# A change to a kernel

A Trainium2 kernel in raw Bass for eight cores. Each change is traced through the code before it is run; then its result is given, and at the end why.

## The inputs

The reference program's inputs, by name, type and shape, before any split over the cores:

~~~text
x: float32 [16, 64, 512]
ctx_4096: float32 [16, 64, 512]
mask_1x1xSxS2_bk0: bool [1, 1, 64, 64]
L0_ffn_weight: float32 [512, 512]
L0_ffn_bias: float32 [512]
L0_ffn_centroids: float32 [64, 512]
L0_ffn_assignments: int32 [512]
L1_xattn_Wq: float32 [512, 4096]
L1_xattn_Wk: float32 [512, 1024]
L1_xattn_Wv: float32 [512, 1024]
L1_xattn_Wo: float32 [4096, 512]
L1_xattn_q_norm_w: float32 [128]
L1_xattn_k_norm_w: float32 [128]
L1_ffn_W: float32 [512, 512]
L1_ffn_b: float32 [512]
L1_ffn_A: float32 [64, 512]
L1_ffn_B: float32 [512, 64]
L1_ffn_gate_w: float32 [4, 512]
L1_ffn_gate_b: float32 [4]
L2_xattn_Wq: float32 [512, 4096]
L2_xattn_Wk: float32 [512, 1024]
L2_xattn_Wv: float32 [512, 1024]
L2_xattn_Wo: float32 [4096, 512]
L2_ffn_W_gate: float32 [1376, 512]
L2_ffn_W_up: float32 [1376, 512]
L2_ffn_W_down: float32 [512, 1376]
L3_ffn_gate_w: int32 [512, 1792]
L3_ffn_gate_z: int32 [4, 1792]
L3_ffn_gate_s: float32 [4, 1792]
L3_ffn_up_w: int32 [512, 1792]
L3_ffn_up_z: int32 [4, 1792]
L3_ffn_up_s: float32 [4, 1792]
L3_ffn_down_w: int32 [1792, 512]
L3_ffn_down_z: int32 [14, 512]
L3_ffn_down_s: float32 [14, 512]
~~~

## The kernel

This version passes the check below. Parts that the changes do not touch are left out, as marked.

~~~python
from contextlib import ExitStack
import numpy as np
import concourse.bass as bass
from concourse import mybir
F32 = mybir.dt.float32
F32R = mybir.dt.float32r
BF16 = mybir.dt.bfloat16
I32 = mybir.dt.int32
U8 = mybir.dt.uint8
ALU = mybir.AluOpType
ACT = mybir.ActivationFunctionType
AX = mybir.AxisListType
P = 128
CORES = 8
B, C, N = 16, 64, 512
D = N
KT = D // P
T = B * C
NT = T // P
BATCHES = P // C
NC = 64
HG, HD, GROUPS = 4, 128, 8
FF = 1376
# ... lines 24 to 30 left out
PIECE = 2 * D
RAW, HIGH = 8, 3
# ... lines 33 to 35 left out
        last = pe.matmul(ps, m.xT[:, k, :], w[:, i * width:(i + 1) * width], start=(k == 0), stop=(k == KT - 1))
    return last
def split_product(pe, ps, x, w, start, stop):
    pe.matmul(ps, x[0], w[0], start=start, stop=False)
    pe.matmul(ps, x[0], w[1], start=False, stop=False)
    return pe.matmul(ps, x[1], w[0], start=False, stop=stop)
# ... lines 42 to 46 left out
        self.beside = lambda eng, g: None
        self.steps_scalar = self.steps_vector = self.steps_tensor = self.steps_gpsimd = lambda eng, *more: {}
        self.scalar_early = self.vector_early = nothing
class Order:
    def __init__(self, eng, sem):
        self.eng, self.sem, self.count = eng, sem, 0
    def link(self, ins):
        ins.then_inc(self.sem, 1)
        self.count += 1
        self.eng.wait_ge(self.sem, self.count)
def run(schedule, parts):
    for step, i in schedule:
        if step in parts:
            parts[step](i)
# ... lines 61 to 65 left out
    for _ in range(3):
# ... lines 67 to 91 left out
class Piece:
    def __init__(self, rows, cols, src, used):
        self.rows, self.cols, self.src, self.used = slice(0, rows), slice(0, cols), src, used
class Stream:
    def __init__(self, m):
        self.raw = [m.sb(f"weights_{i}", [P, PIECE]) for i in range(RAW)]
        self.loaded = [m.sem(f"weights_{i}_loaded") for i in range(RAW)]
        self.hi = [m.sb(f"weights_high_{i}", [P, PIECE], F32R) for i in range(HIGH)]
        self.lo = [m.sb(f"weights_low_{i}", [P, PIECE], F32R) for i in range(HIGH)]
# ... lines 101 to 112 stand in the diff
            if n in self.between:
                self.between[n](sp)
            if n >= RAW:
                sp.wait_ge(*self.order[n - RAW].used)
            sp.dma_start(self.raw[n % RAW][piece.rows, piece.cols], piece.src).then_inc(self.loaded[n % RAW], 16)
    def plain(self, pe, name):
        n = self.at[name]
        pe.wait_ge(self.loaded[n % RAW], 16 * (n // RAW + 1))
        return self.raw[n % RAW]
    def high(self, act, name):
        n, k = self.at[name], self.split_of[name]
        act.wait_ge(self.loaded[n % RAW], 16 * (n // RAW + 1))
        if k >= HIGH:
            act.wait_ge(*self.splits[k - HIGH][1])
        act.activation(self.hi[k % HIGH][:, :], self.raw[n % RAW][:, :], ACT.Copy).then_inc(self.s_high, 1)
    def low(self, ve, name):
# ... lines 129 to 134 stand in the diff
        return self.hi[k % HIGH], self.lo[k % HIGH]
class Memory:
    def __init__(self, nc, ctx, dram):
        self.nc, self.ctx, self.d = nc, ctx, dram
        self.scope = ctx
        self.ctxT_own = self.sb("ctx_turned_own", [P, KT, P])
        self.xn = self.sb("x_normed", [P, D])
        self.xT = self.sb("x_normed_turned", [P, KT, P])
        self.xh, self.xl = (self.sb(f"x_turned_{h}", [P, KT, P], F32R) for h in ("high", "low"))
# ... lines 144 to 147 left out
        self.half, self.tmp = self.sb("rsqrt_half", [P, 8]), self.sb("rsqrt_tmp", [P, 8])
        self.ones_row, self.ones_col = self.sb("ones_row", [1, P]), self.sb("ones_col", [P, 1])
        self.ps = [ctx.enter_context(nc.psum_tensor(f"bank{i}", [P, 512], F32)) for i in range(8)]
        self.s_const, self.s_ident, self.s_ones = self.sem("constants_loaded"), self.sem("ident_loaded"), self.sem("ones_ready")
        self.s_order = self.sem("vector_order")
        self.s_xn, self.s_turned, self.s_xT = self.sem("x_normed"), self.sem("x_turned"), self.sem("xT_ready")
        self.s_xh, self.s_xl = self.sem("x_turned_high"), self.sem("x_turned_low")
        self.s_x, self.s_half = self.sem("x_final"), self.sem("first_half_used")
        self.halves = 0
        self.x_own = self.sb("x_own", [P, D])
        self.stream = Stream(self)
# ... lines 159 to 163 left out
        self.group_sems = {h: self.sem(f"group_{h}") for h in (
            "q", "kv", "projected", "v_copied", "q_ready", "k_ready", "q_turned", "k_turned", "qT_copied", "kT_copied",
            "scores", "exp", "rtotal", "probs_gpsimd", "probs_vector", "probs_turned", "probT_copied", "heads", "heads_copied")}
    def sb(self, name, shape, dt=F32):
        return self.scope.enter_context(self.nc.sbuf_tensor(f"sb_{name}", shape, dt))
    def sem(self, name):
        return self.ctx.enter_context(self.nc.semaphore(name))
def keep_running(m, pe, bank, n):
    for _ in range(n):
# ... lines 173 to 177 left out
        last = pe.transpose(m.ps[bank][:, k * P:(k + 1) * P], m.xn[:, k * P:(k + 1) * P], m.ident[:, :])
    last.then_inc(m.s_turned, 1)
def keep_turned(m, act, layer, bank):
    act.wait_ge(m.s_turned, turned(layer))
    act.activation(m.xT[:, :, :], m.ps[bank][:, :].rearrange("p (k t) -> p k t", k=KT), ACT.Copy).then_inc(m.s_xT, 1)
# ... lines 183 to 185 left out
def context_and_clusters(m, beside, keys):
    ph = Phase()
# ... lines 188 to 228 left out
    s_rows = [m.sem(f"l0_rows_loaded_{u}") for u in range(2)]
    s_own = m.sem("l0_own_rows_loaded")
    s_x2, s_c2 = ([m.sem(f"l0_{h}_loaded_{u}") for u in range(BUFFERS)] for h in ("x", "ctx"))
    s_high, s_low = m.sem("l0_high_parts"), m.sem("l0_low_parts")
    s_iota = m.sem("c0_iota")
    s_xn, s_score, s_nb, s_exp = m.sem("l0_xn"), m.sem("l0_scores"), m.sem("l0_nbias"), m.sem("l0_exp")
    s_turn, s_pT, s_val = m.sem("l0_probT"), [m.sem(f"l0_probT_copied_{u}") for u in range(2)], m.sem("l0_out")
    s_onorm, s_oT = m.sem("l0_out_normed"), m.sem("l0_out_turned")
    s_xn2, s_x2t, s_x2T = m.sem("c0_xn"), m.sem("c0_xn_turned"), m.sem("c0_xT")
    s_sd, s_sdr, s_sdc = m.sem("c0_deviation"), m.sem("c0_deviation_row"), m.sem("c0_deviation_row_copied")
    s_dot, s_shift, s_cexp, s_hits = m.sem("c0_dots"), m.sem("c0_shifted"), m.sem("c0_exp"), m.sem("c0_hits")
    s_cnt, s_miss, s_nmiss, s_flag = m.sem("c0_count"), m.sem("c0_missing_ready"), m.sem("c0_missing_sum"), m.sem("c0_flag")
    s_densec = m.sem("c0_dense_copied")
    s_dense, s_chitb, s_col, s_qsel = m.sem("c0_dense"), m.sem("c0_hit_wide"), m.sem("c0_column"), m.sem("c0_row_hit")
    s_oown, s_order = m.sem("c0_owner_ready"), m.sem("l0_vector_order")
    def stream():
# ... lines 245 to 248 left out
    ph.stream = stream
# ... lines 250 to 257 left out
    def sync(sp):
# ... lines 259 to 269 left out
        sp.dma_start(owner[:, :], m.d["c0_owner"].to_broadcast([NC, D])).then_inc(m.s_const, 16)
        sp.dma_start(m.x_own[:, :], m.d["x"][0:P, :]).then_inc(s_own, 16)
    ph.sync = sync
# ... lines 273 to 286 left out
    first = [("norm", (0, 1)), ("split", 0), ("norm", (1, 1 + BATCHES))]
# ... lines 288 to 300 left out
    def gpsimd(pool):
        def split(i):
            u, w = i % 2, slot(i)
            pool.wait_ge(s_high, 2 * i + 1)
            pool.tensor_tensor(cs[u][second_half, :], c2[w][second_half, :], cs[u][second_half, :].bitcast(F32), ALU.subtract).then_inc(s_low, 1)
            pool.wait_ge(s_low, 2 * i + 1)
            pool.wait_ge(s_high, 2 * i + 2)
            pool.tensor_tensor(xs[1][u][:, :], x2[w][:, :], xs[0][u][:, :].bitcast(F32), ALU.subtract).then_inc(s_low, 1)
# ... lines 309 to 313 left out
    ph.gpsimd = gpsimd
    def scalar(act):
# ... lines 316 to 320 left out
        def split(i):
# ... lines 322 to 325 left out
            act.activation(cs[u][:, :], c2[w][:, :], ACT.Copy).then_inc(s_high, 1)
            act.wait_ge(s_xn, i + 1)
            act.activation(xs[0][u][:, :], x2[w][:, :], ACT.Copy).then_inc(s_high, 1)
        def scores(s):
# ... lines 330 to 333 left out
            at = s - start_of(t)
# ... lines 335 to 368 left out
    ph.scalar = scalar
    def vector(ve, after):
        order = Order(ve, s_order)
# ... lines 372 to 392 left out
        def split(i):
            w = slot(i)
            ve.tensor_scalar(x2[w][:, :], x2[w][:, :], mean_var[:, w, 0:1], rstd[:, w:w + 1], ALU.subtract, ALU.mult).then_inc(s_xn, 1)
        def scores(s):
# ... lines 397 to 427 left out
        def rows(t):
# ... lines 429 to 437 left out
        def dots(t):
# ... lines 439 to 441 left out
            ve.tensor_scalar(hits[min(t, 1)][r, :], tail_ps[r, 0:NC], dmx[r, 0:1], None, ALU.subtract).then_inc(s_shift, 1)
# ... lines 443 to 482 left out
    ph.vector = vector
    def tensor(pe):
        def scores(s):
# ... lines 486 to 582 left out
    ph.tensor = tensor
    return ph
def attention(m, rotary, n, layer, beside, keys=None):
    ph = Phase()
# ... lines 587 to 594 left out
    _, kv_ps, qT_ps, kT_ps, s_ps, pT_ps, o_ps, y_ps = m.ps
    q_ps = [y_ps if g == 1 else m.ps[0] for g in range(G)]
    S = lambda h: m.sem(f"{n}_{h}")
    base = GROUPS if rotary else 0
    A = lambda h: m.group_sems[h]
# ... lines 600 to 603 left out
    s_pt, s_pT, s_o, s_oc = A("probs_turned"), A("probT_copied"), A("heads"), A("heads_copied")
    s_tab = S("tables_loaded")
    if rotary:
# ... lines 607 to 614 left out
        s_th, s_mk, s_rot, s_k0, s_o0 = S("tanh"), S("masked"), S("q_products"), S("k_products"), S("heads_first_batch")
    else:
        sq = m.sb(f"{n}_squares", [P, HG + 2, HD])
        ss, rs = m.sb(f"{n}_mean_square", [P, HG + 2]), m.sb(f"{n}_rms", [P, HG + 2])
        nw, wqk = m.sb(f"{n}_norm_w", [P, 2]), m.sb(f"{n}_norm_w_product", [P, 1])
        kvT = m.sb(f"{n}_kvT", [P, KT, BATCHES, 2, C])
        s_wqk, s_nb, s_sq = S("norm_w_product"), S("nbias"), S("squares")
        s_kvT = S("kvT_ready")
# ... lines 623 to 628 stand in the diff
        schedule += [("q_first", 1), ("turn_q", 0), ("turn_k", 0), ("scores", 0), ("q", 1), ("use_q", 1), ("kv", 1), ("turn_p", 0),
                     ("high_first", 2), ("high_rest", 2), ("low_x", 0), ("low_first", 2), ("heads", 0), ("low_rest", 2)]
    else:
        schedule += [*queries(1), ("turn_q", 0), ("turn_k", 0), ("use_q", 1), ("scores", 0), ("high_first", 2), ("low_x", 0), ("low_first", 2),
                     ("kv", 1), ("turn_p", 0), ("high_rest", 2), ("heads", 0), ("low_rest", 2)]
    for g in range(1, G):
        schedule += [("turn_q", g), ("turn_k", g)]
        schedule += [("q_first", g + 1)] if g + 1 < G else []
        schedule += [("scores", g)]
        schedule += [("q", g + 1), ("use_q", g + 1)] if g + 1 < G else [("project", g - 1)]
        schedule += [("high_first", g + 2), ("low_first", g + 2)] if not rotary else []
        schedule += [("kv", g + 1)] if g + 1 < G else []
# ... lines 641 to 647 stand in the diff
        schedule += [("keys", 0)] if g + 3 == G else []
    schedule += [("keys_values", 0), ("project", G - 1)]
    def pieces(step, g):
        return {"q_first": [f"{n}_wq{g}_0"], "q": [f"{n}_wq{g}_1"], "kv": [] if rotary else [f"{n}_wkv{g}"],
                "project": [f"{n}_wo{g}_0", f"{n}_wo{g}_1"], "project_first": [f"{n}_wo{g}_0"], "project_rest": [f"{n}_wo{g}_1"]}.get(step, [])
    def early_stream(g0, g1):
        for g in range(g0, g1):
            m.stream.add(f"{n}_wkv{g}", P, PIECE, w_d[g][:, 2 * PIECE:3 * PIECE], (s_early, g + 1))
# ... lines 656 to 663 left out
    def early_keep(act, g0, g1, bank):
        act.wait_ge(s_early, g1)
        act.activation(kvs[:, g0:g1, :], m.ps[bank][:, 0:(g1 - g0) * KV].rearrange("p (g c) -> p g c", g=g1 - g0), ACT.Copy).then_inc(s_kept, 1)
    def early_kept(eng, g):
        eng.wait_ge(s_kept, KEPT[g])
    ph.early_stream, ph.early_products, ph.early_keep, ph.early_kept = early_stream, early_products, early_keep, early_kept
    def stream():
        for step, g in schedule:
            first, last = {"q_first": (0, None), "q": (PIECE, s_q), "kv": (2 * PIECE, s_kv), "project": (3 * PIECE, s_wo),
                           "project_first": (3 * PIECE, None), "project_rest": (4 * PIECE, s_wo)}.get(step, (0, None))
# ... lines 674 to 680 stand in the diff
    ph.schedule = schedule
    def sync(sp):
        if rotary:
            sp.dma_start(cosk[:, :], m.d["cosk"]).then_inc(s_tab, 16)
            sp.dma_start(sink[:, :], m.d["sink"]).then_inc(s_tab, 16)
            for b in range(BATCHES):
                sp.dma_start(mask_in[b * C:(b + 1) * C, :], m.d["mask"]).then_inc(s_tab, 16)
        else:
            sp.dma_start(nw[:, :], m.d[f"{n}_norm_w"]).then_inc(s_tab, 16)
    ph.sync = sync
    def scalar_first(act):
        act.wait_ge(m.s_const, 64)
# ... lines 693 to 698 stand in the diff
        def use_q(g):
            if rotary:
                pool.wait_ge(s_rot, g + 1)
                if g:
                    pool.wait_ge(s_qt, base + g)
                pool.tensor_tensor(qn[:, :, :], qa[:, :, :], qb[:, :, :], ALU.add).then_inc(s_qn, 1)
        def scores(g):
# ... lines 706 to 712 stand in the diff
            act.wait_ge(m.s_xT, turned(layer))
            for b in range(BATCHES):
                act.activation(kvT[:, :, b, 1, :], m.xT[:, :, b * C:(b + 1) * C], ACT.Copy).then_inc(s_kvT, 1)
        def highs(steps, g):
            for step in steps:
                if splits(step, g):
                    m.stream.high(act, *pieces(step, g))
        def use_q(g):
            if rotary:
                if g == 0:
                    act.wait_ge(m.s_xT, turned(layer))
                    act.activation(m.xh[:, :, :], m.xT[:, :, :], ACT.Copy).then_inc(m.s_xh, 1)
            else:
# ... lines 726 to 728 left out
                act.activation(sq[:, 0:HG, :], q_ps[g][:, :].rearrange("p (h d) -> p h d", h=HG), ACT.Square).then_inc(s_sq, 1)
                if g == 0:
                    act.activation(m.xh[:, :, :], m.xT[:, :, :], ACT.Copy).then_inc(m.s_xh, 1)
                    act.wait_ge(s_kvT, 2 * BATCHES)
                    act.activation(kvh[:, :, :, :, :], kvT[:, :, :, :, :], ACT.Copy).then_inc(m.s_xh, 1)
        def kv(g):
            if not rotary:
                act.wait_ge(s_kv, base + g + 1)
                src = kv_ps[:, :].rearrange("p (b w) -> p b w", b=2)
                act.activation(sq[:, HG:HG + 2, :], src[:, :, 0:HD], ACT.Square).then_inc(s_sq, 1)
                act.activation(v[:, g % 2, :, :], src[:, :, HD:KV], ACT.Copy).then_inc(s_v, 1)
        def turn_q(g):
# ... lines 741 to 743 left out
            act.activation(qT[:, :, :, :].rearrange("p b h r -> p h b r"), qT_ps[:, :].rearrange("p (h b r) -> p h b r", h=HG, b=BATCHES),
                           ACT.Copy).then_inc(s_qT, 1)
        def turn_k(g):
            act.wait_ge(s_kt, base + g + 1)
            if rotary:
                act.activation(kT[:, 0, :], kT_ps[:, 0:P], ACT.Copy).then_inc(s_kT, 1)
            else:
                act.wait_ge(s_wqk, 1)
                act.activation(kT[:, :, :], kT_ps[:, 0:2 * P].rearrange("p (b t) -> p b t", b=2), ACT.Copy, scale=wqk[:, 0:1]).then_inc(s_kT, 1)
        def scores(g):
# ... lines 754 to 762 left out
                for j in range(4):
                    last = act.activation(prob[:, j, :], s_ps[:, j * KEYS:(j + 1) * KEYS], ACT.Exp, bias=nb[:, j:j + 1], accum_out=tot[:, j:j + 1])
                last.then_inc(s_e, 1)
        def high_first(g):
# ... lines 767 to 779 stand in the diff
        keep_turned(m, act, layer + 1, 0)
    ph.scalar = scalar
    def vector_early(ve, order):
        ve.wait_ge(s_tab, 64)
        order.link(ve.tensor_copy(mask[:, :], mask_in[:, :]))
        order.link(ve.tensor_reduce(anyk[:, :], mask[:, :], AX.X, ALU.max))
        order.link(ve.tensor_scalar(none[:, :], anyk[:, :], -1.0, 1.0, ALU.mult, ALU.add))
        order.link(ve.tensor_scalar(mask[:, :], mask[:, :], none[:, 0:1], -1.0, ALU.max, ALU.add))
# ... lines 788 to 790 left out
    ph.vector_early = vector_early
    def vector(ve, order):
# ... lines 793 to 800 left out
        half = HD // 2
        low, high = slice(0, half), slice(half, HD)
        def use_q(g):
            if rotary:
                src = q_ps[g][:, :].rearrange("p (h d) -> p h d", h=HG)
# ... lines 806 to 811 left out
                ve.tensor_tensor(qb[:, :, high], src[:, :, low], wide(sinq, high), ALU.mult).then_inc(s_rot, 1)
        def kv(g):
            if rotary:
# ... lines 815 to 820 left out
                ve.tensor_tensor(kb[:, high], k[:, low], sink[:, high], ALU.mult).then_inc(s_k0, 1)
                ve.wait_ge(s_k0, g + 1)
                ve.tensor_tensor(kn[:, 0, :], ka[:, :], kb[:, :], ALU.add).then_inc(s_kn, 1)
            else:
# ... lines 825 to 831 left out
                ve.tensor_tensor(qn[:, :, :], q_ps[g][:, :].rearrange("p (h d) -> p h d", h=HG),
                                 rs[:, 0:HG].unsqueeze(2).broadcast_to([P, HG, HD]), ALU.mult).then_inc(s_qn, 1)
                ve.wait_ge(s_v, base + g + 1)
                ve.tensor_tensor(kn[:, :, :], kv_ps[:, :].rearrange("p (b w) -> p b w", b=2)[:, :, 0:HD],
                                 rs[:, HG:w].unsqueeze(2).broadcast_to([P, 2, HD]), ALU.mult).then_inc(s_kn, 1)
        def scores(g):
# ... lines 838 to 840 left out
            if rotary:
                ve.wait_ge(s_th, g + 1)
                ve.tensor_tensor(prob[:, :, :], prob[:, :, :], mask[:, :].unsqueeze(1).broadcast_to([P, 4, KEYS]), ALU.add).then_inc(s_mk, 1)
# ... lines 844 to 850 left out
            ve.reciprocal(rt[:, :], tot[:, :]).then_inc(s_rt, 1)
            ve.wait_ge(s_rt, base + g + 1)
            over_total(ve, slice(0, 2)).then_inc(s_pv, 1)
        def heads(g):
            ve.wait_ge(s_o, base + g + 1)
# ... lines 856 to 862 stand in the diff
                    m.stream.low(ve, *pieces(step, g))
        def low_x(_):
            ve.wait_ge(m.s_xh, 3 if rotary else 1)
            ve.tensor_tensor(m.xl[:, :, :], m.xT[:, :, :], m.xh[:, :, :].bitcast(F32), ALU.subtract).then_inc(m.s_xl, 1)
            if not rotary:
                ve.wait_ge(m.s_xh, 2)
                ve.tensor_tensor(kvl[:, :, :, :, :], kvT[:, :, :, :, :], kvh[:, :, :, :, :].bitcast(F32), ALU.subtract).then_inc(m.s_xl, 1)
        def low_first(g):
# ... lines 871 to 873 left out
        run(ph.schedule, dict(use_q=use_q, kv=kv, scores=scores, heads=heads, low_x=low_x, low_first=low_first, low_rest=low_rest,
                              **beside.steps_vector(ve, order)))
# ... lines 876 to 879 left out
    ph.vector = vector
    def tensor(pe):
        def queries_of(g, ks):
            if splits("q", g):
                hi, lo = m.stream.parts(pe, f"{n}_wq{g}_{ks[0] // 2}")
# ... lines 885 to 898 left out
        def kv(g):
# ... lines 900 to 904 left out
            else:
                pe.wait_ge(s_kvT, 2 * BATCHES)
            if splits("kv", g):
                hi, lo = m.stream.parts(pe, f"{n}_wkv{g}")
                pe.wait_ge(m.s_xl, 2)
                for b in range(BATCHES):
                    for k in range(KT):
                        rows = [z[:, k, b, :, :].rearrange("p s r -> p (s r)") for z in (kvh, kvl)]
# ... lines 913 to 917 left out
            for b in range(BATCHES):
                for k in range(KT):
                    rows = kvT[:, k, b, :, :].rearrange("p s r -> p (s r)")
                    last = pe.matmul(kv_ps[:, b * KV:(b + 1) * KV], rows, w[:, k * KV:(k + 1) * KV], start=(k == 0), stop=(k == KT - 1))
            last.then_inc(s_kv, 1)
        def turn_q(g):
# ... lines 924 to 929 left out
        def turn_k(g):
# ... lines 931 to 936 left out
        def scores(g):
# ... lines 938 to 941 left out
            for b in range(BATCHES):
                for hp in range(2):
                    at = hp * 2 + b if rotary else b * 2 + hp
# ... lines 945 to 947 left out
        def turn_p(g):
# ... lines 949 to 952 left out
            for j in range(2 if rotary else 4):
                src = prob[:, 2 * j:2 * j + 2, :].rearrange("p b k -> p (b k)") if rotary else prob[:, j, :]
                last = pe.transpose(pT_ps[:, j * P:(j + 1) * P], src, m.ident[:, :])
            last.then_inc(s_pt, 1)
        def heads(g):
# ... lines 958 to 962 left out
            if g:
                pe.wait_ge(s_oc, base + g)
            for b in range(BATCHES):
                r = slice(b * C, (b + 1) * C)
                lhs, rhs = (kvs[r, g, HD:KV], pT[r, 0:256]) if rotary else (v[:, g % 2, b, :], pT[:, b * 256:(b + 1) * 256])
                if rotary and b:
                    pe.wait_ge(s_o0, g + 1)
                last = pe.matmul(o_ps[:, b * 256:(b + 1) * 256], lhs, rhs, start=True, stop=True)
                if rotary and b == 0:
# ... lines 972 to 977 stand in the diff
                last = pe.matmul(y_ps[:, :], o[:, h, :, :].rearrange("p b r -> p (b r)"), w[:, c],
                                 start=(g == 0 and h == 0), stop=(g == G - 1 and h == HG - 1))
            return last
        def project_first(g):
            pe.wait_ge(s_oc, base + g + 1)
# ... lines 983 to 985 left out
        def project(g):
            project_first(g)
            project_rest(g)
        run(ph.schedule, dict(q_first=q_first, q=q, kv=kv, turn_q=turn_q, turn_k=turn_k, scores=scores, turn_p=turn_p, heads=heads,
                               project=project, project_first=project_first, project_rest=project_rest, **beside.steps_tensor(pe)))
# ... lines 991 to 993 left out
    ph.tensor = tensor
    return ph
def ranked_linear(m, after):
    ph = Phase()
    ag, bb, gb = m.sb("r1_a_gate", [P, KT, RG]), m.sb("r1_b", [MR + 1, D]), m.sb("r1_gate_b", [P, 4])
    sc, eq, cum, ex = (m.sb(f"r1_{n}", [P, 4]) for n in ("scores", "is_best", "taken", "exp"))
    best, nbest, total, top, weight = (m.sb(f"r1_{n}", [P, 1]) for n in ("best", "nbest", "total", "top", "weight"))
    ranked, rT = m.sb("r1_ranked", [P, MR]), m.sb("r1_rankedT", [MR + 1, P])
    hg_ps, y_ps, rT_ps = m.ps[1], m.ps[2], m.ps[3]
    S = lambda h: m.sem(f"r1_{h}")
    s_small, s_init, s_hg, s_nb, s_ex, s_rk, s_rT, s_rc, s_y, s_w = (S(h) for h in (
        "small_loaded", "init", "hg", "nbest", "exp", "ranked", "rankedT", "rankedT_copied", "y", "w_used"))
    def stream():
# ... lines 1007 to 1009 left out
    ph.stream = stream
# ... lines 1011 to 1014 left out
    ph.sync = sync
    def scalar(act):
# ... lines 1017 to 1019 left out
        act.activation(rT[0:MR, :], rT_ps[0:MR, 0:P], ACT.Copy).then_inc(s_rc, 1)
        after.early_keep(act, 7, GROUPS, 1)
        keep_turned(m, act, 4, 5)
    ph.scalar = scalar
# ... lines 1024 to 1047 left out
    ph.vector = vector
    def tensor(pe):
# ... lines 1050 to 1063 left out
        pe.matmul(y_ps[:, :], rT[:, :], bb[:, :], start=False, stop=True).then_inc(s_y, 1)
        after.early_products(pe, 7, GROUPS, 1)
        turn_tokens(m, pe, 4, 5)
    ph.tensor = tensor
    return ph
def gated_feedforward(m, beside):
    ph = Phase()
    chunks = [(c, min(512, FF - c)) for c in range(0, FF, 512)]
    blocks = [(i, min(P, FF - i)) for i in range(0, FF, P)]
    PER = 512 // P
    sil = [m.sb(f"f2_silu_{u}", [P, 512]) for u in range(2)]
    hid = m.sb("f2_hidden", [P, FF])
    hT = m.sb("f2_hiddenT", [P, len(blocks), P])
    g_ps, u_ps, hT_ps, y_ps = m.ps[1:3], m.ps[3:5], m.ps[5:7], m.ps[7]
    S = lambda h: m.sem(f"f2_{h}")
    s_g, s_u, s_sil, s_hid, s_ht, s_hT, s_y = (S(h) for h in ("gate", "up", "silu", "hidden", "hidden_turned", "hiddenT_copied", "y"))
    s_scales = S("row_scales")
    pairs = lambda c: [blocks[b:min(b + 2, c * PER + PER)] for b in range(c * PER, min(len(blocks), (c + 1) * PER), 2)]
    schedule = [("gate", 0), ("up", 0), ("gate", 1), ("up", 1), ("turn", 0), ("gate", 2), ("up", 2), ("turn", 1), ("down", 0), ("down", 1), ("turn", 2), ("down", 2)]
    def pieces(step, c):
        return [f"f2_{step}{c}_{h}" for h in range(2 if step in ("gate", "up") else len(pairs(c)))] if step != "turn" else []
    def stream():
        for step, c in schedule:
            names = pieces(step, c)
            for h, name in enumerate(names):
                ends = {"gate": s_g, "up": s_u, "down": s_y}[step]
                used = (ends, c + 1) if h + 1 == len(names) else next_half(m)
# ... lines 1091 to 1098 left out
                else:
                    at, width = chunks[c]
                    first = KT * at + h * KT // 2 * width
                    m.stream.add(name, P, KT // 2 * width, m.d[f"f2_{step}"][:, first:first + KT // 2 * width], used)
    ph.stream = stream
    def turned_blocks(c):
        mine = blocks[c * PER:(c + 1) * PER]
        full = sum(rows == P for _, rows in mine)
        first = c * PER
        out = [(hT[:, first:first + full, :], hT_ps[c % 2][:, 0:full * P].rearrange("p (b t) -> p b t", t=P))]
        if full < len(mine):
            rows = mine[-1][1]
            out += [(hT[0:rows, first + full, :], hT_ps[c % 2][0:rows, full * P:(full + 1) * P])]
        return out
    def scalar(act):
        def gate(c):
            w = chunks[c][1]
            act.wait_ge(s_g, c + 1)
            if c >= 2:
                act.wait_ge(s_hid, c - 1)
            if c == 0:
                act.wait_ge(s_scales, 1)
            act.activation(sil[c % 2][:, 0:w], g_ps[c % 2][:, 0:w], ACT.Silu, scale=m.rstd[:, 0:1]).then_inc(s_sil, 1)
# ... lines 1122 to 1126 left out
        run(schedule, dict(gate=gate, turn=turn))
    ph.scalar = scalar
    def vector(ve, order):
        row_scales(m, ve, order)
        ve.sem_inc(s_scales, 1)
        def up(c):
            at, w = chunks[c]
            ve.wait_ge(s_sil, c + 1)
            ve.wait_ge(s_u, c + 1)
            ve.scalar_tensor_tensor(hid[:, at:at + w], u_ps[c % 2][:, 0:w], m.rstd[:, 0:1], sil[c % 2][:, 0:w], ALU.mult, ALU.mult).then_inc(s_hid, 1)
        def down(c):
            beside.beside(ve, c)
        run(schedule, dict(up=up, down=down))
# ... lines 1140 to 1142 left out
    ph.vector = vector
    def tensor(pe):
        pe.wait_ge(m.s_xT, turned(5))
        def project(c, name, ps, done):
            w = chunks[c][1]
            if c >= 2:
                pe.wait_ge(s_hid, c - 1)
# ... lines 1150 to 1152 left out
        def gate(c):
            project(c, "f2_gate", g_ps, s_g)
        def up(c):
            project(c, "f2_up", u_ps, s_u)
        def turn(c):
            pe.wait_ge(s_hid, c + 1)
# ... lines 1159 to 1163 left out
        def down(c):
            pe.wait_ge(s_hT, c + 1)
            for h, pair in enumerate(pairs(c)):
                w = m.stream.plain(pe, f"f2_down{c}_{h}")
                for at, (_, rows) in enumerate(pair):
                    b = c * PER + 2 * h + at
                    cols = slice(at * D, (at + 1) * D)
                    last = pe.matmul(y_ps[:, :], hT[0:rows, b, :], w[0:rows, cols], start=(b == 0), stop=(b == len(blocks) - 1))
                last.then_inc(*((s_y, 1) if h + 1 == len(pairs(c)) else (m.s_half, 1)))
        run(schedule, dict(gate=gate, up=up, turn=turn, down=down))
    ph.tensor = tensor
    return ph
def linear_attention(m, beside):
    ph = Phase()
    ek, ekT = m.sb("n3_k_exp", [P, D]), m.sb("n3_kT", [P, KT, P])
    HEADS = P // 8
# ... lines 1180 to 1183 left out
    ctx = m.sb("n3_ctx", [P, D])
    kT_ps, kv_ps, y_ps, yT_ps = m.ps[1], m.ps[5], m.ps[2], m.ps[3:5]
    S = lambda h: m.sem(f"n3_{h}")
    s_in, s_nb, s_ek, s_kt, s_kT, s_kv, s_kvm, s_eq, s_yT, s_yn, s_y = (S(h) for h in (
        "loaded", "nbias", "k_exp", "k_turned", "kT_copied", "kv", "kv_masked", "q_exp", "yT", "y_over_den", "y"))
    def load(sp):
        sp.dma_start(blocks[:, :], m.d["blocks"]).then_inc(s_in, 16)
        sp.dma_start(ctx[:, :], m.d["ctx"]).then_inc(s_in, 16)
    ph.load = load
    def steps_scalar(act):
        def keys_exp(_):
            act.wait_ge(s_nb, 1)
            act.activation(ek[:, :], ctx[:, :], ACT.Exp, bias=nb[:, 0:1], accum_out=tot[:, :]).then_inc(s_ek, 1)
        def keys_turn(_):
            act.wait_ge(s_kt, 1)
            act.activation(ekT[:, :, :], kT_ps[:, :].rearrange("p (k c) -> p k c", k=KT), ACT.Copy).then_inc(s_kT, 1)
        return dict(keys_exp=keys_exp, keys_turn=keys_turn)
    ph.steps_scalar = steps_scalar
# ... lines 1202 to 1206 left out
        return dict(keys=keys)
    ph.steps_vector = steps_vector
# ... lines 1209 to 1214 left out
    ph.vector_masked = vector_masked
    def steps_tensor(pe):
# ... lines 1217 to 1226 left out
        return dict(keys_turn=keys_turn, keys_values=keys_values)
    ph.steps_tensor = steps_tensor
# ... lines 1229 to 1231 left out
    ph.scalar = scalar
    def vector(ve, order):
        beside.vector_early(ve)
        for h in range(2):
            ks = slice(2 * h, 2 * h + 2)
            src = yT_ps[h][:, 0:2 * (P + HEADS)].rearrange("p (k n) -> p k n", k=2)
# ... lines 1238 to 1246 left out
    ph.vector = vector
# ... lines 1248 to 1262 left out
    ph.tensor = tensor
    return ph
def quantised_feedforward(m):
    ph = Phase()
    PARTS = 3
# ... lines 1268 to 1284 left out
    DEEP = 3
    LAG = 4
    sil = m.sb("f3_silu", [P, 2, P])
    hid, hrem = (m.sb(f"f3_{h}", [P, DEEP, P]) for h in ("hidden", "hidden_rest"))
    hp = [m.sb(f"f3_hidden_part_{i}", [P, DEEP, P], BF16) for i in range(PARTS)]
    scaled = [a.rearrange("p b h r -> p (b h) r").rearrange("p (g x) r -> p g (x r)", g=KT) for a in (m.qT,)] + [m.pT[:, :].rearrange("p (g t) -> p g t", g=KT)]
    g_ps, u_ps, d_ps = m.ps[0:2], m.ps[2:4], m.ps[5:7]
    misc_ps = m.ps[7]
    S = lambda h: m.sem(f"f3_{h}")
# ... lines 1294 to 1301 stand in the diff
        pool.dma_start(zz[:, :, :].rearrange("r j n -> r (j n)"), m.d["f3_zero_rows"]).then_inc(s_zz, 16)
    ph.load_zeros = load_zeros
    def load(sp):
        for dst, src in ((sgu[:, :, :, :], m.d["f3_scales"].rearrange("p (j t g) -> p j t g", j=2, t=QT)),
                         (sd[:, :, :], m.d["f3_down_scales"].rearrange("p (k g) -> p k g", k=KT)),
# ... lines 1307 to 1310 left out
            sp.dma_start(dst, src).then_inc(s_small, 16)
    ph.load = load
    def load_weights(pool, i):
        pool.dma_start(w[:, 2 * i:2 * i + 2, :], m.d["f3_w"][2 * i:2 * i + 2].rearrange("t p n -> p t n")).then_inc(s_w[i // 2], 16)
    ph.load_weights = load_weights
    schedule = []
    for t in range(QT + 3):
# ... lines 1318 to 1320 left out
        schedule += [("down", t - 3)] if t >= 3 else []
    def gpsimd(pool):
        def gate_up(t):
            u = t % 2
            pool.wait_ge(s_us, t + 1)
            pool.tensor_tensor(scaled[u][:, 0:2, :], scaled[u][:, 0:2, :], scaled[u][:, 2:4, :], ALU.add).then_inc(s_add, 1)
            pool.wait_ge(s_add, 2 * t + 1)
# ... lines 1328 to 1339 stand in the diff
        act.wait_ge(m.s_turned, turned(7))
        src = m.ps[0][:, :].rearrange("p (k t) -> p k t", k=KT)
        act.activation(xT[:, :, :], src, ACT.Copy).then_inc(m.s_xT, 1)
        act.activation(xp[0][:, :, :], src, ACT.Copy).then_inc(s_parts, 1)
        act.wait_ge(s_rem, 1)
        act.activation(xp[1][:, :, :], rem[:, :, :], ACT.Copy).then_inc(s_parts, 1)
        def gate_up(t):
            u = t % 2
            act.wait_ge(s_u, t + 1)
            if t >= 2:
                act.wait_ge(s_hid, t - 1)
            for g in range(KT):
                last = act.activation(scaled[u][:, g, :], u_ps[u][:, g * P:(g + 1) * P], ACT.Copy, scale=sgu[:, 1, t, g:g + 1])
            last.then_inc(s_us, 1)
            act.wait_ge(s_acc, KT * (t + 1))
            act.activation(sil[:, u, :], acc[:, u, :], ACT.Silu).then_inc(s_sil, 1)
        def hidden(t):
            w = t % DEEP
# ... lines 1358 to 1368 stand in the diff
    ph.scalar = scalar
    def scale_zeros(ve):
        ve.wait_ge(s_small, 128)
        ve.scalar_tensor_tensor(szd[:, :], szd_z[:, :], -1.0, szd[:, :], ALU.mult, ALU.mult).then_inc(s_sz, 1)
        ve.tensor_copy(in_tile_b[:, :, :], in_tile[:, :, :]).then_inc(s_sz, 1)
    ph.scale_zeros = scale_zeros
    def vector(ve, order):
        ve.wait_ge(s_parts, 1)
        ve.wait_ge(m.s_xT, turned(7))
        ve.tensor_tensor(rem[:, :, :], xT[:, :, :], xp[0][:, :, :], ALU.subtract).then_inc(s_rem, 1)
        ve.wait_ge(s_parts, 2)
        ve.wait_ge(s_rem, 1)
        ve.tensor_tensor(xp[2][:, :, :], rem[:, :, :], xp[1][:, :, :], ALU.subtract).then_inc(s_rem, 1)
        sums = misc_ps[0:ROWS, 0:P]
        ve.wait_ge(s_xs, 1)
        for i in range(2):
            ve.tensor_copy(xs_part[i][:, :], sums if i == 0 else xs_rest[0][:, :]).then_inc(s_xsp, 1)
            ve.wait_ge(s_xsp, i + 1)
            ve.scalar_tensor_tensor(xs_rest[i][:, :], xs_part[i][:, :], minus_above[:, i:i + 1], sums if i == 0 else xs_rest[0][:, :],
                                    ALU.mult, ALU.add).then_inc(s_xsr, 1)
# ... lines 1389 to 1391 left out
        def gate_up(t):
            u, w = t % 2, t % DEEP
            ve.wait_ge(s_g, t + 1)
# ... lines 1395 to 1398 left out
            for g in range(KT):
                part, scale = g_ps[u][:, g * P:(g + 1) * P], sgu[:, 0, t, g:g + 1]
                if g == 0:
                    gate = ve.tensor_scalar(a, part, scale, None, ALU.mult)
                else:
                    gate = ve.scalar_tensor_tensor(a, part, scale, a, ALU.mult, ALU.add)
                gate.then_inc(s_acc, 1)
                if before >= 0:
                    add_down(before, g)
                if g + 1 < KT:
                    ve.wait_ge(s_acc, KT * t + g + 1)
        def hidden(t):
            u, w = t % 2, t % DEEP
# ... lines 1412 to 1418 stand in the diff
            scale = sd[:, k, t:t + 1]
            if t == 0:
                ins = ve.tensor_scalar(a, ps, scale, None, ALU.mult)
            else:
                if k == 0:
                    ve.wait_ge(s_dacc, t)
                ins = ve.scalar_tensor_tensor(a, ps, scale, a, ALU.mult, ALU.add)
# ... lines 1426 to 1432 left out
        run(schedule, dict(gate_up=gate_up, hidden=hidden, down=down))
        ve.wait_ge(s_y, 1)
        ve.tensor_tensor(m.x_own[:, :], m.x_own[:, :], m.ps[1][:, :], ALU.add).then_inc(m.s_x, 1)
    ph.vector = vector
    def tensor(pe):
# ... lines 1438 to 1447 left out
        def gate_up(t):
# ... lines 1449 to 1453 left out
            for j, (ps, done, taken) in enumerate(((g_ps, s_g, s_acc), (u_ps, s_u, s_us))):
# ... lines 1455 to 1457 left out
                for g in range(KT):
                    c = (j * KT + g) * P
                    for i in range(PARTS):
                        last = pe.matmul(ps[u][:, g * P:(g + 1) * P], w[:, t, c:c + P], xp[i][:, g, :], start=False, stop=(g == KT - 1 and i == PARTS - 1))
# ... lines 1462 to 1468 stand in the diff
                last = pe.matmul(misc_ps[0:QT, P:2 * P], in_tile_b[:, t, :], hp[i][:, u, :], start=(t == 0 and i == 0), stop=(t == QT - 1 and i == PARTS - 1))
            last.then_inc(s_hs, 1)
            if t >= 2:
                pe.wait_ge(s_dacc, t - 1)
            for k in range(KT):
                c = 2 * D + k * P
# ... lines 1475 to 1477 left out
        run(schedule, dict(gate_up=gate_up, down=down))
        pe.wait_ge(s_hsc, 1)
        pe.wait_ge(s_acc, KT * QT)
# ... lines 1481 to 1485 left out
    ph.tensor = tensor
    return ph
def build(nc, dram, out):
    with ExitStack() as ctx:
        m = Memory(nc, ctx, dram)
        m.f3_w = m.sb("f3_w", [P, QT, 3 * D], BF16)
        s_stored = m.sem("stored")
        beside, beside_first, beside_latent, beside_gated, beside_linear = (Phase() for _ in range(5))
# ... lines 1494 to 1499 stand in the diff
            layer.stream()
        beside_first.scalar_early = latent.scalar_first
        def beside_gpsimd(pool, g):
            if g < QT // 2:
                quantised.load_weights(pool, g)
        beside_latent.beside, beside_latent.vector_early = beside_gpsimd, rotary.vector_early
# ... lines 1506 to 1508 left out
        beside.beside = clear_late
        def load_late(sp):
            sp.wait_ge(m.group_sems["q"], GROUPS + 1)
# ... lines 1512 to 1514 left out
        beside.steps_scalar, beside.steps_vector, beside.steps_tensor = linear.steps_scalar, linear.steps_vector, linear.steps_tensor
        beside.vector_last = linear.vector_masked
        beside_gated.beside = lambda ve, c: quantised.scale_zeros(ve) if c == 0 else None
# ... lines 1518 to 1520 left out
        def _(sp):
# ... lines 1522 to 1528 left out
        def _(act):
# ... lines 1530 to 1532 left out
        def _(ve):
# ... lines 1534 to 1539 left out
        def _(pool):
# ... lines 1541 to 1543 left out
        def _(pe):
# ... lines 1545 to 1547 left out
def lay_out(v):
# ... lines 1549 to 1569 left out
    gate, up, down = a["L2_ffn_W_gate"].T, a["L2_ffn_W_up"].T, a["L2_ffn_W_down"].T
# ... lines 1571 to 1588 left out
    x, ctx = (a[s].reshape(NT, P, D) for s in ("x", "ctx_4096"))
# ... lines 1590 to 1592 left out
    for core in range(CORES):
# ... lines 1594 to 1609 left out
~~~

## The check

Each version is built for the chip and then run in the instruction-level simulator with its race detector on. The run must end, and the outputs must be finite and agree with the reference within bounds. A version can fail by a data race, a semaphore race, a deadlock, NaN or inf, wrong values, a read of memory that it has not written, or a refusal by the build. The simulator fills memory that was never written with NaN and refuses most reads of bytes that still belong to an earlier tile.

## Change 1, to the kernel above

~~~diff
--- before.py
+++ after.py
@@ -101,12 +101,20 @@
         self.s_high, self.s_low = m.sem("weights_high"), m.sem("weights_low")
         self.order, self.at, self.between = [], {}, {}
         self.splits, self.split_of = [], {}
-    def add(self, name, rows, cols, src, used, split=False):
+        self.s_out_high, self.s_out_low = m.sem("weights_out_high"), m.sem("weights_out_low")
+        self.out_splits, self.out_of = [], {}
+    def out_ring(self, m, part):
+        return [m.sb(f"weights_out_{part}_{i}", [P, PIECE], F32R) for i in range(2)]
+    def add(self, name, rows, cols, src, used, split=False, out=False):
         self.at[name] = len(self.order)
         if split:
             self.split_of[name] = len(self.splits)
             self.splits.append((name, used))
             used = (self.s_low, len(self.splits))
+        if out:
+            self.out_of[name] = len(self.out_splits)
+            self.out_splits.append((name, used))
+            used = (self.s_out_low, len(self.out_splits))
         self.order.append(Piece(rows, cols, src, used))
     def load(self, sp):
         for n, piece in enumerate(self.order):
@@ -129,6 +137,20 @@
         n, k = self.at[name], self.split_of[name]
         ve.wait_ge(self.s_high, k + 1)
         ve.tensor_tensor(self.lo[k % HIGH][:, :], self.raw[n % RAW][:, :], self.hi[k % HIGH][:, :].bitcast(F32), ALU.subtract).then_inc(self.s_low, 1)
+    def out_high(self, act, name):
+        n, k = self.at[name], self.out_of[name]
+        act.wait_ge(self.loaded[n % RAW], 16 * (n // RAW + 1))
+        if k >= 2:
+            act.wait_ge(*self.out_splits[k - 2][1])
+        act.activation(self.out_hi[k % 2][:, :], self.raw[n % RAW][:, :], ACT.Copy).then_inc(self.s_out_high, 1)
+    def out_low(self, pool, name):
+        n, k = self.at[name], self.out_of[name]
+        pool.wait_ge(self.s_out_high, k + 1)
+        pool.tensor_tensor(self.out_lo[k % 2][:, :], self.raw[n % RAW][:, :], self.out_hi[k % 2][:, :].bitcast(F32), ALU.subtract).then_inc(self.s_out_low, 1)
+    def out_parts(self, pe, name):
+        k = self.out_of[name]
+        pe.wait_ge(self.s_out_low, k + 1)
+        return self.out_hi[k % 2], self.out_lo[k % 2]
     def parts(self, pe, name):
         k = self.split_of[name]
         pe.wait_ge(self.s_low, k + 1)
@@ -623,6 +645,7 @@
         kvh, kvl = (m.sb(f"{n}_kvT_{h}", [P, KT, BATCHES, 2, C], F32R) for h in ("high", "low"))
     w_d = m.d[f"{n}_w"]
     splits = lambda step, g: g < GROUPS and g >= NATIVE and step in (("q_first", "q") if rotary else ("q_first", "q", "kv"))
+    out_split = lambda g: rotary and 1 <= g < GROUPS - 1
     queries = lambda g: [("q_first", g), ("q", g)]
     schedule = [("kv", 0), *queries(0), ("use_q", 0)] if rotary else [*queries(0), ("use_q", 0), ("kv", 0)]
     if rotary:
@@ -641,7 +664,7 @@
         schedule += [("keys_turn", 0)] if g + 1 == G else []
         schedule += [("project_first", g - 1)] if rotary and g + 1 < G else []
         schedule += [("turn_p", g)]
-        schedule += [("high_first", g + 2), ("high_rest", g + 2), ("low_first", g + 2)] if rotary else [("high_rest", g + 2)]
+        schedule += [("high_first", g + 2), ("high_rest", g + 2), ("out_splits", g), ("low_first", g + 2)] if rotary else [("high_rest", g + 2)]
         schedule += [("keys_exp", 0)] if g + 2 == G else []
         schedule += [("project_rest" if rotary else "project", g - 1)] if g + 1 < G else []
         schedule += [("heads", g), ("low_rest", g + 2)]
@@ -674,7 +697,8 @@
             names = pieces(step, g)
             for h, name in enumerate(names):
                 used = (last, base + g + 1) if last and h + 1 == len(names) else next_half(m)
-                m.stream.add(name, P, PIECE, w_d[g][:, first + h * PIECE:first + (h + 1) * PIECE], used, split=splits(step, g))
+                m.stream.add(name, P, PIECE, w_d[g][:, first + h * PIECE:first + (h + 1) * PIECE], used, split=splits(step, g),
+                             out=out_split(g) and step.startswith("project"))
         if keys:
             keys.early_stream(5, 7)
     ph.stream = stream
@@ -693,6 +717,11 @@
         for b in range(BATCHES):
             act.activation(kvT[:, :, b, 0, :], m.ctxT_own[:, :, b * C:(b + 1) * C], ACT.Copy).then_inc(s_kvT, 1)
     ph.scalar_first = scalar_first
+    def allocate_out():
+        nonlocal oh, ol
+        oh, ol = (m.sb(f"{n}_heads_{h}", [P, HG, BATCHES, C], F32R) for h in ("high", "low"))
+    oh = ol = None
+    ph.allocate_out = allocate_out
     def over_total(eng, j):
         return eng.tensor_tensor(prob[:, j, :], prob[:, j, :], rt[:, j].unsqueeze(2).broadcast_to([P, 2, KEYS]), ALU.mult)
     def gpsimd(pool):
@@ -706,7 +735,11 @@
             pool.wait_ge(s_rt, base + g + 1)
             over_total(pool, slice(2, 4)).then_inc(s_pn, 1)
             beside.beside(pool, g)
-        run(ph.schedule, dict(use_q=use_q, scores=scores, **beside.steps_gpsimd(pool)))
+        def out_lows(g):
+            if out_split(g):
+                for half in range(2):
+                    m.stream.out_low(pool, f"{n}_wo{g}_{half}")
+        run(ph.schedule, dict(use_q=use_q, scores=scores, out_splits=out_lows, **beside.steps_gpsimd(pool)))
     ph.gpsimd = gpsimd
     def scalar(act):
         if not rotary:
@@ -767,13 +800,17 @@
             highs(("q_first",), g)
         def high_rest(g):
             highs(("q", "kv"), g)
+        def out_highs(g):
+            if out_split(g):
+                for half in range(2):
+                    m.stream.out_high(act, f"{n}_wo{g}_{half}")
         def turn_p(g):
             cols = 4 * KEYS
             act.wait_ge(s_pt, base + g + 1)
             if g:
                 act.wait_ge(s_o, base + g)
             act.activation(pT[:, 0:cols], pT_ps[:, 0:cols], ACT.Copy).then_inc(s_pT, 1)
-        run(ph.schedule, dict(use_q=use_q, kv=kv, turn_q=turn_q, turn_k=turn_k, scores=scores, turn_p=turn_p, high_first=high_first, high_rest=high_rest,
+        run(ph.schedule, dict(use_q=use_q, kv=kv, turn_q=turn_q, turn_k=turn_k, scores=scores, turn_p=turn_p, high_first=high_first, high_rest=high_rest, out_splits=out_highs,
                                **beside.steps_scalar(act)))
         if keys:
             keys.early_keep(act, 5, 7, 4)
@@ -856,7 +893,12 @@
             if g:
                 ve.wait_ge(s_wo, base + g)
             src = o_ps[:, :].rearrange("p (b h r) -> p b h r", b=BATCHES, h=HG)
-            ve.tensor_copy(o[:, :, :, :].rearrange("p h b r -> p b h r"), src).then_inc(s_oc, 1)
+            by_batch = lambda t: t[:, :, :, :].rearrange("p h b r -> p b h r")
+            if out_split(g):
+                order.link(ve.tensor_copy(by_batch(oh), src))
+                ve.tensor_tensor(by_batch(ol), src, by_batch(oh).bitcast(F32), ALU.subtract).then_inc(s_oc, 1)
+            else:
+                ve.tensor_copy(by_batch(o), src).then_inc(s_oc, 1)
         def lows(steps, g):
             for step in steps:
                 if splits(step, g):
@@ -972,6 +1014,12 @@
                     last.then_inc(s_o0, 1)
             last.then_inc(s_o, 1)
         def two_heads(g, half):
+            if out_split(g):
+                hi, lo = m.stream.out_parts(pe, f"{n}_wo{g}_{half}")
+                for h in (2 * half, 2 * half + 1):
+                    c = slice(h % 2 * D, (h % 2 + 1) * D)
+                    last = split_product(pe, y_ps[:, :], [z[:, h, :, :].rearrange("p b r -> p (b r)") for z in (oh, ol)], (hi[:, c], lo[:, c]), False, False)
+                return last
             w = m.stream.plain(pe, f"{n}_wo{g}_{half}")
             for h in (2 * half, 2 * half + 1):
                 c = slice(h % 2 * D, (h % 2 + 1) * D)
@@ -1294,8 +1342,9 @@
     s_w = [S(f"w_loaded_{i}") for i in range((QT + 3) // 4)]
     s_small, s_sz, s_zz = S("small_loaded"), S("scale_zero_ready"), S("zero_rows_loaded")
     s_parts, s_rem, s_xs, s_xsp, s_xsr = S("x_parts"), S("x_rest"), S("x_sums"), S("x_sums_part"), S("x_sums_rest")
-    s_g, s_u, s_acc, s_sil, s_hid, s_hp0, s_hp1, s_hp2, s_hrem = (S(h) for h in (
-        "gate", "up", "scaled", "silu", "hidden", "hidden_part_0", "hidden_part_1", "hidden_part_2", "hidden_rest"))
+    s_g, s_u, s_acc, s_sil, s_hid, s_hpa, s_hpp = (S(h) for h in (
+        "gate", "up", "scaled", "silu", "hidden", "hidden_parts_scalar", "hidden_parts_gpsimd"))
+    first_done, second_done = (lambda t: 2 * t + 1), (lambda t: 2 * t + 2)
     s_us, s_add = S("up_scaled"), S("up_added")
     s_d, s_dacc, s_hs, s_hsc, s_y = (S(h) for h in ("down", "down_scaled", "hidden_sums", "hidden_sums_copied", "y"))
     def load_zeros(pool):
@@ -1328,12 +1377,12 @@
             pool.tensor_tensor(scaled[u][:, 0, :], scaled[u][:, 0, :], scaled[u][:, 1, :], ALU.add).then_inc(s_add, 1)
         def hidden(t):
             w = t % DEEP
-            pool.wait_ge(s_hp0, t + 1)
-            pool.tensor_tensor(hrem[:, w, :], hid[:, w, :], hp[0][:, w, :], ALU.subtract).then_inc(s_hrem, 1)
+            pool.wait_ge(s_hpa, first_done(t))
+            pool.tensor_tensor(hrem[:, w, :], hid[:, w, :], hp[0][:, w, :], ALU.subtract).then_inc(s_hpp, 1)
         def last_parts(t):
             w = t % DEEP
-            pool.wait_ge(s_hp1, t + 1)
-            pool.tensor_tensor(hp[2][:, w, :], hrem[:, w, :], hp[1][:, w, :], ALU.subtract).then_inc(s_hp2, 1)
+            pool.wait_ge(s_hpa, second_done(t))
+            pool.tensor_tensor(hp[2][:, w, :], hrem[:, w, :], hp[1][:, w, :], ALU.subtract).then_inc(s_hpp, 1)
         run(schedule, dict(gate_up=gate_up, hidden=hidden, last_parts=last_parts))
     ph.gpsimd = gpsimd
     def scalar(act):
@@ -1358,11 +1407,11 @@
             act.wait_ge(s_hid, t + 1)
             if t >= DEEP:
                 act.wait_ge(s_d, t - DEEP + 1)
-            act.activation(hp[0][:, w, :], hid[:, w, :], ACT.Copy).then_inc(s_hp0, 1)
+            act.activation(hp[0][:, w, :], hid[:, w, :], ACT.Copy).then_inc(s_hpa, 1)
         def last_parts(t):
             w = t % DEEP
-            act.wait_ge(s_hrem, t + 1)
-            act.activation(hp[1][:, w, :], hrem[:, w, :], ACT.Copy).then_inc(s_hp1, 1)
+            act.wait_ge(s_hpp, first_done(t))
+            act.activation(hp[1][:, w, :], hrem[:, w, :], ACT.Copy).then_inc(s_hpa, 1)
         run(schedule, dict(gate_up=gate_up, hidden=hidden, last_parts=last_parts))
         act.wait_ge(s_hs, QT)
         act.activation(hs[:, :], misc_ps[0:QT, P:2 * P], ACT.Copy).then_inc(s_hsc, 1)
@@ -1412,7 +1461,7 @@
             ve.wait_ge(s_sil, t + 1)
             ve.wait_ge(s_add, 2 * t + 2)
             if t >= DEEP:
-                ve.wait_ge(s_hrem, t - DEEP + 1)
+                ve.wait_ge(s_hpp, first_done(t - DEEP))
             ve.tensor_tensor(hid[:, w, :], sil[:, u, :], scaled[u][:, 0, :], ALU.mult).then_inc(s_hid, 1)
         def add_down(t, k):
             a, ps = out_acc[:, k, :], d_ps[t % 2][:, k * P:(k + 1) * P]
@@ -1462,7 +1511,7 @@
                 last.then_inc(done, 1)
         def down(t):
             u = t % DEEP
-            pe.wait_ge(s_hp2, t + 1)
+            pe.wait_ge(s_hpp, second_done(t))
             if t == 0:
                 pe.wait_ge(s_sz, 2)
             for i in range(PARTS):
@@ -1494,6 +1543,11 @@
         rotary = attention(m, True, "a2", 4, beside)
         with ExitStack() as m.scope:
             first, latent, ranked = context_and_clusters(m, beside_first, rotary), attention(m, False, "a1", 2, beside_latent, rotary), ranked_linear(m, rotary)
+        m.scope = ctx
+        m.stream.out_hi = m.stream.out_ring(m, "high")
+        with ExitStack() as m.scope:
+            m.stream.out_lo = m.stream.out_ring(m, "low")
+            rotary.allocate_out()
         m.scope = ctx
         gated, linear, quantised = gated_feedforward(m, beside_gated), linear_attention(m, beside_linear), quantised_feedforward(m)
         for layer in (first, latent, ranked, rotary, gated):
~~~

### Trace

1. The hunks in order.
 - `Stream`: semaphores `s_out_high`, `s_out_low`; two-slot rings `out_hi`, `out_lo` of [P, 1024] F32R; `add(..., out=)` moves a raw slot's release to `s_out_low`; methods `out_high`, `out_low`, `out_parts`.
 - Attention: `out_split` true for rotary groups 1 to 6; step `out_splits` after `high_rest`; `stream()` marks the project pieces; `allocate_out` makes `oh`, `ol`.
 - Engines: gpsimd gets `out_lows`, scalar `out_highs`, vector `heads` writes `oh`/`ol`, tensor `two_heads` uses `split_product` into `y_ps`.
 - Quantised phase: `s_hp0`, `s_hp1`, `s_hp2`, `s_hrem` become `s_hpa` (scalar) and `s_hpp` (gpsimd).
 - `build`: `out_hi` in `ctx`; `out_lo`, `oh`, `ol` in a scope closed at once.

2. Semaphore count. Two added in `Stream`, four removed and two added in the quantised phase: the total is unchanged, so 256 is no new concern.

3. Names. `allocate_out` uses `nonlocal oh, ol`; `oh = ol = None` binds both in `attention`. `build` calls `rotary.allocate_out()` after that, and `heads` and `two_heads` read them only when emitted. For `latent`, `out_split` is False. `pieces("out_splits", g)` falls to `[]`, so the stream gets no extra piece from the new step.

4. Index order. Taking eight rotary groups, project pieces are added as wo1_0, wo1_1, wo2_0, ... wo6_1, since `project_first(g-1)` precedes `project_rest(g-1)` and group 6 uses `project`, which lists both halves. So wo{g}_{h} has k = 2(g−1)+h, from 0 to 11. `out_highs(g)` and `out_lows(g)` visit the halves in the same order, so `s_out_high` and `s_out_low` reach k+1 at piece k. Groups 0 and 7 stay plain.

5. Can the raw ring starve? Per loop trip the stream order is wq{g+1}_0, wq{g+1}_1, wo{g-1}_0, wo{g-1}_1. Scalar at trip g needs wo{g}_1 loaded, whose slot belonged to the piece eight earlier.
 - g=1: order wq0_0, wq0_1, wq1_0, wq1_1, wq2_0, wq2_1, wo0_0, wo0_1, wq3_0, wq3_1, wo1_0, wo1_1; eight before wo1_1 is wq1_1, used before the loop.
 - g=4: eight before wo4_1 is wo2_1, released by `out_low` in trip 2.
 - g=6: trip 7 has no wq, so eight before wo6_1 is wq6_1, finished earlier.
 Intermediate loads, such as wq{g+2}, need only wq{g}. No load waits on the step that waits for it.

6. Does the wait on `out_splits[k - 2][1]` close a cycle? At trip 3, wo3_0 (k=4) waits for the end of `project_first(2)`, and wo3_1 (k=5) for `s_wo` from `project_rest(2)`. Tensor reaches the latter after `turn_p(3)`, which needs scalar's `scores(3)` and gpsimd's `scores(3)`, both earlier in their queues. Tensor also needs wo2_1 in `out_parts`, made by gpsimd in trip 2. Scalar's own `turn_p(3)` precedes `out_splits(3)`. Every edge points back in the schedule; k=0 and k=1 take no wait.

7. Ring hazards. `out_hi[k % 2]` is rewritten only after tensor finished piece k−2. `out_lo[k % 2]` is written after `pool.wait_ge(self.s_out_high, k + 1)`, so it inherits that order. Raw slots have two readers, scalar and gpsimd; SP waits for `s_out_low`, which gpsimd raises after reading and after scalar's increment. Both readers are covered.

8. `heads` for g=1: `order.link(ve.tensor_copy(by_batch(oh), src))` increments and waits, so the subtraction does not read `oh` early; this matters, as the Trainium skill's page "VectorE: DVE Perf Modes" says the drain does not make a same-engine read after write safe. Its inputs are one PSUM operand and one SBUF operand, legal for that engine. `s_oc` rises only on the second instruction, and tensor waits on it. Reuse for g=2 follows `ve.wait_ge(s_wo, base + g)`, after `project_rest(1)`.

9. Accumulation. `split_product(..., False, False)` adds hi·hi, hi·lo and lo·hi into `y_ps`. Group 0 opens the bank with start=True in the plain path, group 7 closes it with stop. Each triple uses F32R on both sides. `x[0]` is [P, 128] after the rearrange, `hi[:, c]` is [P, 512]: one bank. Gpsimd's `out_low` touches SBUF only.

10. Aliasing. `out_lo` is 2·4096 = 8192 bytes, `oh` and `ol` 2048 each: 12288 bytes given back. `gated_feedforward` allocates first: silu 2·2048, hid 5504, hT 5632, in all 15232. If closed scopes are reused in stack order, the gated buffers cover the whole freed region, so linear's `ctx`, loaded during rotary, lies above it. The first gated write is `act.activation(sil...)` behind `s_g`, raised by matmuls after rotary's projections; matmuls complete in program order. `hid` waits for `s_u`, similarly. That question closes.

11. `out_hi`, `out_lo`, `oh`, `ol` reuse bytes of the first three phases. Scalar first writes `out_hi` in trip 1 of rotary, after `turn_p(1)`, which depends on rotary's queries and hence on the token values that close the ranked phase. The late loads, shifted up by 8192 bytes, wait for `sp.wait_ge(m.group_sems["q"], GROUPS + 1)`, the first rotary query product. The SBUF total cannot be formed from the printed allocations.

12. Merged semaphores. Each has one incrementing engine, so the meaning depends on the order of `hidden` and `last_parts`. If they alternate, hidden(0), last_parts(0), hidden(1), the values are 1, 2, 3: gpsimd waits 1 for hp0(0), scalar waits 1 for the remainder, gpsimd waits 2 for hp1(0), tensor waits 2 for hp2(0). At t=3, vector waits `first_done(0)` = 1, the old remainder wait; middle t=5 gives 11 and 12; the last gives 2QT.

13. If hidden(1) preceded last_parts(0), gpsimd's value 2 would be the remainder of t=1, and tensor could read hp[2] of t=0 too early. The schedule lines that settle this, 1318 to 1320, are left out; the printed formulas agree only with alternation, and no printed line contradicts it.

14. Weighing: no printed line yields a failure. The riskiest new access is tensor's read of `hp[2]` through `pe.wait_ge(s_hpp, second_done(t))`, sound under alternation but with its schedule unseen; a data race would be the result otherwise. For the output split the riskiest is the rewrite of `out_hi`, closed by `act.wait_ge(*self.out_splits[k - 2][1])`. The forecast is a pass, with that reservation and the unsummed space.

Verdict before the run: it passes the check (chance of passing: 69 in 100).

### Result

The version passed the check.

## Why change 1 passed

A near version failed with a data race:

~~~text
RaceCondition: Single-core race (core 0)
WRITE(sb_a2_heads_low) without proper synchronization with prior op WRITE(sb_n3_blocks) that updates n3_loaded to 16, but this WRITE only waited on n3_loaded >= 0. The prior op is SDMA packets on HWDGE queue of SP (qSPDynamicHW) engines 0,1,2,3,4,5,6,7,8,9,10,11,12,13,14,15 (#83 on engine 0).
Prior Instruction I-189 :  SP DMACopy wait:S[group_q]>=9 out=[dt.float32@sb_n3_blocks_set:[[128, 128], [1, 128]]] in=[dt.float32@in_blocks_set:[[128, 128], [1, 128]]] queue=qSPDynamicHW mode=Copy oob_is_err=True cce_op=AluOpType.bypass single_packet=False ant_dge_precooked=True  update:S[n3_loaded]+=16
[cut]
~~~

From that version to this one:

~~~diff
--- before.py
+++ after.py
@@ -104,6 +104,6 @@
         self.s_out_high, self.s_out_low = m.sem("weights_out_high"), m.sem("weights_out_low")
         self.out_splits, self.out_of = [], {}
-    def out_rings(self, m):
-        self.out_lo, self.out_hi = ([m.sb(f"weights_out_{h}_{i}", [P, PIECE], F32R) for i in range(2)] for h in ("low", "high"))
+    def out_ring(self, m, part):
+        return [m.sb(f"weights_out_{part}_{i}", [P, PIECE], F32R) for i in range(2)]
     def add(self, name, rows, cols, src, used, split=False, out=False):
         self.at[name] = len(self.order)
@@ -1545,6 +1545,7 @@
             first, latent, ranked = context_and_clusters(m, beside_first, rotary), attention(m, False, "a1", 2, beside_latent, rotary), ranked_linear(m, rotary)
         m.scope = ctx
+        m.stream.out_hi = m.stream.out_ring(m, "high")
         with ExitStack() as m.scope:
-            m.stream.out_rings(m)
+            m.stream.out_lo = m.stream.out_ring(m, "low")
             rotary.allocate_out()
         m.scope = ctx
~~~

The risky place is in `build`, where `with ExitStack() as m.scope:` closes at once and its bytes are free for the allocations that follow: `gated`, then `linear` and `quantised`.

Per partition, this version gives back 12288 bytes: `out_lo` 8192, `oh` 2048, `ol` 2048. `gated_feedforward`, first after it, takes 4096 + 5504 + 5632 = 15232 and so covers all of it. Linear's buffers, loaded or written while rotary runs, start 2944 bytes above. `m.stream.out_hi = m.stream.out_ring(m, "high")`, outside the scope, keeps it so.

In the near version `m.stream.out_rings(m)` put both rings inside: 20480 bytes, of which 5248 stay uncovered, with `ol` at 18432 to 20480. Linear's `ek` and `ekT` take 15232 to 19328, and `blocks` likely follows, inside `ol`; its allocation line is not printed. The message names that pair: `WRITE(sb_a2_heads_low)` against `sb_n3_blocks`, whose load waits only for `S[group_q]>=9`. Vector's write of `ol` waited on `n3_loaded >= 0`, that is, not at all.

The deciding rule, from the code and confirmed by the message: reused bytes need an order between old and new users. Stack-order reuse is inferred. The pass settles nothing about the chip; there, neither version was run.

The trace in hindsight. The forecast was right. Step 10 decided it: 15232 bytes of gated buffers over 12288 freed, so linear's late load lies above.

Step 5: "need only wq{g}" fails at g=1: eight before wq3_0 stands wq0_0, not wq1_0. It is used earlier still, so nothing changes.

Step 6: "Every edge points back in the schedule" is false. In trips 2 to 6 scalar's `out_splits(g)` waits, for its second half, on `s_wo` from `project_rest(g-1)`, which stands after `out_splits(g)` in the schedule. There is still no cycle, because nothing that tensor needs up to that `project_rest(g-1)` comes from `out_splits(g)` or a later step.

Step 10 assumed stack-order reuse; the near version's message fits it. It checked `sil` and `hid`, but not `hT`, which at 9600 to 15232 covers the end of `oh` and all of `ol`; the pass reports no race there.

Steps 12 and 13 rested on left-out schedule lines, and step 11 left the space total open. The result settles both for the simulator and build.

To carry over. When buffers go into a scope that closes before later phases allocate, add up the freed bytes and the next allocations in order: any buffer loaded early must fall outside the freed region or wait for its last user.
